# A change to a kernel

A Trainium2 kernel in raw Bass. Each change is traced through the code before it is run; then its result is given, and at the end why.

## The inputs

The reference program's inputs, by name, type and shape:

~~~text
r_dense_features: float32 [512, 128]
ids: int32 [512, 26]
tbl_0: float32 [1000, 128]
tbl_1: float32 [1000, 128]
tbl_2: float32 [125000, 128]
tbl_3: float32 [1000, 128]
tbl_4: float32 [12500, 128]
tbl_5: float32 [12500, 128]
tbl_6: float32 [1000, 128]
tbl_7: float32 [1250, 128]
tbl_8: float32 [1000, 128]
tbl_9: float32 [12500, 128]
tbl_10: float32 [12500, 128]
tbl_11: float32 [1000, 128]
tbl_12: float32 [1000, 128]
tbl_13: float32 [1250, 128]
tbl_14: float32 [1000, 128]
tbl_15: float32 [1000, 128]
tbl_16: float32 [1000, 128]
tbl_17: float32 [12500, 128]
tbl_18: float32 [1000, 128]
tbl_19: float32 [12500, 128]
tbl_20: float32 [1000, 128]
tbl_21: float32 [1250, 128]
tbl_22: float32 [1250, 128]
tbl_23: float32 [1250, 128]
tbl_24: float32 [12500, 128]
tbl_25: float32 [1250, 128]
W_top1: float32 [607, 512]
b_top1: float32 [512]
W_top2: float32 [512, 256]
b_top2: float32 [256]
W_top3: float32 [256, 1]
~~~

## The kernel

This version passes the check below.

~~~python
from contextlib import ExitStack
import numpy as np
import concourse.bass as bass
from concourse import mybir
P = 128
QUAD = 32
BATCH, DIM, SPARSE = 512, 128, 26
FEATS = SPARSE + 1
TILES = BATCH // P
SLOTS = P // 4
HID1, HID2 = 512, 256
N1, N2 = HID1 // P, HID2 // P
COLS = FEATS - 1
CHUNKS = -(-COLS // 4)
BANK = 512
SLOTS_PER_BANK = 16
GROUP = 4
ONEHOT_TABLES = (0, 1, 3, 6, 8)
ONEHOTS = len(ONEHOT_TABLES)
ROWS = 1000
RCHUNKS = 8
RPARTS = ROWS // RCHUNKS
DVE_CHUNKS = 6
DVE_STEP = 3
FIELD_AT = [0] + [1 + n for n in ONEHOT_TABLES] + [1 + n for n in range(SPARSE) if n not in ONEHOT_TABLES]
GATHERED = list(range(1 + ONEHOTS, FEATS))
GROUPS = [[g for g in range(4 * c + 1, 4 * c + 5) if g in GATHERED] for c in range(CHUNKS)]
GROUPS = [group for group in GROUPS if group]
LAST = TILES - 1
LAST_CUT = 5
STAGES = [(t, 0, CHUNKS) for t in range(LAST)] + [(LAST, 0, LAST_CUT), (LAST, LAST_CUT, CHUNKS)]
BESIDE = (3, 0, 0, 2)
AFTER_LOOKUP = [(), (0, 1), (2,), (3,), ()]
L1_AFTER, L3_AFTER = 1, 3
def last_position(c1):
    return min(4 * c1, COLS)
def copies(stage):
    _, c0, c1 = STAGES[stage]
    return 2 * min(4, last_position(c1) - 4 * c0)
def copies_done(stage):
    return sum(copies(u) for u in range(stage + 1))
def groups_of_stage(stage):
    t, c0, c1 = STAGES[stage]
    return [g for g, group in enumerate(GROUPS) if 4 * c0 < group[-1] <= last_position(c1)]
def chunk_rows(c):
    return QUAD * (min(4, COLS - 4 * c) - 1) + FEATS - 1
def tower(nc, dense, ids, oh_ids, tables, w_inter, w_dense, b1, w2, b2, w3, out):
    fp32, fp32r, i32 = mybir.dt.float32, mybir.dt.float32r, mybir.dt.int32
    ALU, ACT = mybir.AluOpType, mybir.ActivationFunctionType
    with ExitStack() as ctx:
        def sb(name, shape, dt=fp32):
            return ctx.enter_context(nc.sbuf_tensor(name, shape, dt))
        def pb(name, cols):
            return ctx.enter_context(nc.psum_tensor(name, [P, cols], fp32))
        def sem(name):
            return ctx.enter_context(nc.semaphore(name))
        ids_sb = sb("ids_sb", [P, TILES * SPARSE], i32)
        oh_ids_rows = sb("oh_ids_rows", [ONEHOTS, BATCH], i32)
        oh_ids_r = sb("oh_ids_r", [ONEHOTS, BATCH], fp32r)
        row_pick = sb("row_pick", [ONEHOTS, ONEHOTS, RPARTS], fp32r)
        oh_ids_sb = sb("oh_ids_sb", [RPARTS, ONEHOTS, BATCH], i32)
        rowno_i = sb("rowno_i", [RPARTS, RCHUNKS], i32)
        rowno = sb("rowno", [RPARTS, RCHUNKS])
        minus_rowno = sb("minus_rowno", [RPARTS, RCHUNKS])
        id_off = sb("id_off", [RPARTS, BATCH])
        table_sb = sb("table_sb", [RPARTS, 3, RCHUNKS * DIM])
        table_hi = sb("table_hi", [RPARTS, 2, RCHUNKS * DIM], fp32r)
        table_lo = sb("table_lo", [RPARTS, 2, RCHUNKS * DIM], fp32r)
        onehot = sb("onehot", [RPARTS, RCHUNKS, BATCH], fp32r)
        dense_sb = sb("dense_sb", [P, TILES, DIM])
        gathered = sb("gathered", [P, TILES, len(GATHERED), DIM])
        featT = sb("featT", [P, BATCH, FEATS])
        zT = sb("zT", [P, CHUNKS, BATCH])
        w_inter_sb = sb("w_inter_sb", [P, CHUNKS, HID1])
        w_dense_sb = sb("w_dense_sb", [P, 2, HID1])
        w_dsum = sb("w_dsum", [P, HID1])
        w2_sb = sb("w2_sb", [P, N1, HID2])
        w3_sb = sb("w3_sb", [P, N2])
        b1_sb = sb("b1_sb", [P, N1])
        b2_sb = sb("b2_sb", [P, N2])
        h1 = sb("h1", [P, N1, P])
        h2 = sb("h2", [P, N2, P])
        y_sb = sb("y_sb", [1, BATCH])
        ident = sb("ident", [P, P])
        fill_ps = [pb(f"fill_ps{i}", BANK) for i in range(2)]
        gram_ps = [pb(f"gram_ps{i}", 2 * BANK) for i in range(2)]
        h1_ps = pb("h1_ps", BANK)
        h2_ps = pb("h2_ps", BANK)
        ids_in = sem("ids_in")
        dense_in = sem("dense_in")
        table_in = [sem(f"table_in{k}") for k in range(ONEHOTS)]
        oh_ids_in = [sem(f"oh_ids_in{i}") for i in range(2)]
        oh_rows_in = sem("oh_rows_in")
        oh_rows_ready = sem("oh_rows_ready")
        row_pick_ready = sem("row_pick_ready")
        rowno_int = sem("rowno_int")
        minus_ready = sem("minus_ready")
        rowno_ready = sem("rowno_ready")
        hi_ready = sem("hi_ready")
        lo_ready = sem("lo_ready")
        ids_psum = sem("ids_psum")
        onehot_dve = sem("onehot_dve")
        onehot_act = sem("onehot_act")
        id_off_ready = sem("id_off_ready")
        onehot_used = sem("onehot_used")
        lookup_read = sem("lookup_read")
        w_inter_in = sem("w_inter_in")
        w_dense_in = sem("w_dense_in")
        w2_in = sem("w2_in")
        small_in = sem("small_in")
        rows_in = [[sem(f"rows_in{t}_{g}") for g in range(len(GROUPS))] for t in range(TILES)]
        ident_zero = sem("ident_zero")
        ident_ready = sem("ident_ready")
        zT_zeroed = sem("zT_zeroed")
        dsum_ready = sem("dsum_ready")
        filled = [sem(f"filled{i}") for i in range(2)]
        fill_read = [sem(f"fill_read{i}") for i in range(2)]
        gram_ready = sem("gram_ready")
        z_dve = sem("z_dve")
        z_act = sem("z_act")
        h1_psum = sem("h1_psum")
        h1_ready = sem("h1_ready")
        h1_act = sem("h1_act")
        h2_psum = sem("h2_psum")
        h2_ready = sem("h2_ready")
        y_psum = sem("y_psum")
        y_ready = sem("y_ready")
        out_done = sem("out_done")
        block = ctx.enter_context(nc.Block())
        def fill_no(t, g):
            return 1 + t * len(GROUPS) + g
        def dve_reads(t, g):
            return fill_no(t, g) % 2 == 0 and not transposed_early(t, g)
        def fills_of_bank(bank, upto):
            return (upto - bank + 1) // 2
        def transposed(n):
            return n // 2 + 1
        def lookup_ps(k):
            return gram_ps[k % 2][:, 0:BATCH]
        def group_source(bank, g):
            n = len(GROUPS[g])
            return fill_ps[bank][:, 0:n * P].rearrange("d (f b) -> d b f", f=n)
        def group_target(t, g):
            first = GROUPS[g][0]
            return featT[:, t * P:(t + 1) * P, first:first + len(GROUPS[g])]
        def z_source(stage, j, q):
            _, c0, c1 = STAGES[stage]
            rows = last_position(c1)
            view = gram_ps[stage % 2][QUAD * j:QUAD * j + rows, :].rearrange("i (k w) -> i k w", k=2)
            view = view[:, :, 0:SLOTS_PER_BANK * COLS].rearrange("i k (s g) -> i k s g", g=COLS)
            return view[:, :, :, 4 * c0 + q:rows:4].rearrange("i k s c -> i c k s")
        def z_target(stage, j, q):
            t, c0, c1 = STAGES[stage]
            rows = last_position(c1)
            c1 = c0 + len(range(4 * c0 + q, rows, 4))
            b0 = t * P + j * SLOTS
            return zT[QUAD * q:QUAD * q + rows, c0:c1, b0:b0 + SLOTS].rearrange("i c (k s) -> i c k s", k=2)
        def transposed_early(t, g):
            return t == 0 and any(g in groups for groups in AFTER_LOOKUP)
        def quadrants(stage):
            return range(copies(stage) // 2)
        def layer1_ps(t, n):
            if t == LAST and n >= N1 // 2:
                return gram_ps[len(STAGES) % 2][:, (n - N1 // 2) * P:(n - N1 // 2 + 1) * P]
            return h1_ps[:, n * P:(n + 1) * P]
        def oh_ids_ps(k):
            return (h1_ps, h2_ps)[k % 2][0:RPARTS, :]
        @block.sync
        def _(sp):
            def load_table(k):
                if k >= 3:
                    sp.wait_ge(hi_ready, k - 2)
                    sp.wait_ge(lo_ready, k - 2)
                rows = tables[ONEHOT_TABLES[k]].rearrange("(p c) d -> p (c d)", c=RCHUNKS)
                sp.dma_start(table_sb[:, k % 3, :], rows).then_inc(table_in[k], 16)
            sp.dma_start(ids_sb[:, :], ids).then_inc(ids_in, 16)
            load_table(0)
            sp.dma_start(oh_ids_sb[:, 0, :], oh_ids[0].partition_broadcast(RPARTS)).then_inc(oh_ids_in[0], 16)
            load_table(1)
            sp.dma_start(oh_ids_sb[:, 1:, :], oh_ids[1:].partition_broadcast(RPARTS)).then_inc(oh_ids_in[1], 16)
            sp.dma_start(dense_sb[:, :, :], dense.rearrange("(t p) d -> p t d", p=P)).then_inc(dense_in, 16)
            for k in range(2, ONEHOTS):
                load_table(k)
            sp.dma_start(w_dense_sb[:, :, :], w_dense).then_inc(w_dense_in, 16)
            sp.dma_start(w_inter_sb[:, :, :], w_inter).then_inc(w_inter_in, 16)
            sp.dma_start(w2_sb[:, :, :], w2.rearrange("(k p) n -> p k n", p=P)).then_inc(w2_in, 16)
            sp.dma_start(w3_sb[:, :], w3).then_inc(small_in, 16)
            sp.dma_start(b1_sb[:, :], b1).then_inc(small_in, 16)
            sp.dma_start(b2_sb[:, :], b2).then_inc(small_in, 16)
            sp.wait_ge(y_ready, TILES)
            sp.dma_start(out.rearrange("b a -> a b"), y_sb[:, :]).then_inc(out_done, 16)
            sp.wait_ge(out_done, 16)
        @block.gpsimd
        def _(pool):
            pool.memset(ident[:, :], 0.0).then_inc(ident_zero, 1)
            pool.iota(rowno_i[:, :], pattern=[[1, RCHUNKS]], base=0, channel_multiplier=RCHUNKS) \
                .then_inc(rowno_int, 1)
            pool.wait_ge(ident_zero, 1)
            pool.affine_select(out=ident[:, :], in_=ident[:, :], compare_op=ALU.not_equal, fill=1.0,
                               base=0, pattern=[[-1, P]], channel_multiplier=1).then_inc(ident_ready, 1)
            pool.wait_ge(ids_in, 16)
            for t in range(TILES):
                for g, group in enumerate(GROUPS):
                    for pos in group:
                        table = FIELD_AT[pos] - 1
                        col = t * SPARSE + table
                        pool.indirect_dma_start(
                            out=gathered[:, t, pos - GATHERED[0], :], out_offset=None, in_=tables[table],
                            in_offset=bass.IndirectOffsetOnAxis(ap=ids_sb[:, col:col + 1], axis=0),
                        ).then_inc(rows_in[t][g], 16)
        @block.scalar
        def _(act):
            act.dma_start(oh_ids_rows[:, :], oh_ids).then_inc(oh_rows_in, 16)
            def onehot_to_featT(k):
                act.wait_ge(onehot_used, RCHUNKS * (k + 1))
                nc.scalar.activation(featT[:, :, 1 + k], lookup_ps(k), ACT.Copy).then_inc(lookup_read, 1)
            def fill_to_featT(t, g):
                n = fill_no(t, g)
                if not dve_reads(t, g):
                    act.wait_ge(filled[n % 2], transposed(n))
                    nc.scalar.activation(group_target(t, g), group_source(n % 2, g), ACT.Copy) \
                        .then_inc(fill_read[n % 2], 1)
            def products_to_zT(stage):
                act.wait_ge(gram_ready, stage + 1)
                for j in (2, 3):
                    for q in quadrants(stage):
                        nc.scalar.activation(z_target(stage, j, q), z_source(stage, j, q), ACT.Copy) \
                            .then_inc(z_act, 1)
            def hidden1_last_half():
                act.wait_ge(h1_psum, LAST + 2)
                for n in range(N1 // 2, N1):
                    nc.scalar.activation(h1[:, n, :], layer1_ps(LAST, n), ACT.Relu, bias=b1_sb[:, n:n + 1]) \
                        .then_inc(h1_act, 1)
            def hidden2(t):
                act.wait_ge(h2_psum, t + 1)
                for n in range(N2):
                    nc.scalar.activation(h2[:, n, :], h2_ps[:, n * P:(n + 1) * P], ACT.Relu,
                                         bias=b2_sb[:, n:n + 1]).then_inc(h2_ready, 1)
            def high_parts(k):
                act.wait_ge(table_in[k], 16)
                if k >= 2:
                    act.wait_ge(onehot_used, RCHUNKS * (k - 1))
                nc.scalar.activation(table_hi[:, k % 2, :], table_sb[:, k % 3, :], ACT.Copy).then_inc(hi_ready, 1)
            act.wait_ge(rowno_int, 1)
            nc.scalar.activation(minus_rowno[:, :], rowno_i[:, :], ACT.Copy, scale=-1.0).then_inc(minus_ready, 1)
            act.wait_ge(oh_rows_in, 16)
            nc.scalar.activation(oh_ids_r[:, :], oh_ids_rows[:, :], ACT.Copy).then_inc(oh_rows_ready, 1)
            high_parts(0)
            act.wait_ge(minus_ready, 1)
            for k in range(ONEHOTS):
                act.wait_ge(oh_ids_in[min(k, 1)], 16)
                for c in range(DVE_CHUNKS, RCHUNKS):
                    done = k * (RCHUNKS - DVE_CHUNKS) + c - DVE_CHUNKS
                    if done:
                        act.wait_ge(onehot_act, done)
                    nc.scalar.activation(id_off[:, :], oh_ids_sb[:, k, :], ACT.Abs,
                                         bias=minus_rowno[:, c:c + 1]).then_inc(id_off_ready, 1)
                    if k > 0:
                        act.wait_ge(onehot_used, RCHUNKS * (k - 1) + c + 1)
                    act.wait_ge(id_off_ready, done + 1)
                    nc.scalar.activation(onehot[:, c, :], id_off[:, :], ACT.Relu, bias=1.0, scale=-1.0) \
                        .then_inc(onehot_act, 1)
                if k + 1 < ONEHOTS:
                    high_parts(k + 1)
                if k == 1:
                    act.wait_ge(filled[0], 1)
                    nc.scalar.activation(featT[:, :, 0], fill_ps[0][:, :], ACT.Copy).then_inc(fill_read[0], 1)
                if k >= 1:
                    onehot_to_featT(k - 1)
                    for g in AFTER_LOOKUP[k - 1]:
                        fill_to_featT(0, g)
            onehot_to_featT(ONEHOTS - 1)
            for g in AFTER_LOOKUP[ONEHOTS - 1]:
                fill_to_featT(0, g)
            act.wait_ge(small_in, 48)
            act.wait_ge(zT_zeroed, 2)
            for stage, (t, c0, c1) in enumerate(STAGES):
                for g in groups_of_stage(stage):
                    if not transposed_early(t, g):
                        fill_to_featT(t, g)
                products_to_zT(stage)
                if t > 0 and c0 == 0:
                    hidden2(t - 1)
            hidden1_last_half()
            hidden2(LAST)
        @block.vector
        def _(dve):
            def fill_to_featT(t, g):
                n = fill_no(t, g)
                if dve_reads(t, g):
                    dve.wait_ge(filled[0], transposed(n))
                    nc.vector.tensor_copy(group_target(t, g), group_source(0, g)).then_inc(fill_read[0], 1)
            def products_to_zT(stage):
                dve.wait_ge(gram_ready, stage + 1)
                for j in (0, 1):
                    for q in quadrants(stage):
                        nc.vector.tensor_copy(z_target(stage, j, q), z_source(stage, j, q)).then_inc(z_dve, 1)
            def hidden1(t):
                dve.wait_ge(h1_psum, t + 1)
                for n in range(N1 // 2 if t == LAST else N1):
                    nc.vector.tensor_scalar(h1[:, n, :], layer1_ps(t, n), b1_sb[:, n:n + 1], 0.0,
                                            ALU.add, ALU.max).then_inc(h1_ready, 1)
            def scores(t):
                dve.wait_ge(y_psum, t + 1)
                nc.vector.tensor_copy(y_sb[0:1, t * P:(t + 1) * P], h2_ps[0:1, N2 * P:(N2 + 1) * P]) \
                    .then_inc(y_ready, 1)
            nc.vector.memset(zT[:, :, 0:LAST * P], 0.0).then_inc(zT_zeroed, 1)
            dve.wait_ge(ident_ready, 1)
            of_pick = [ONEHOTS, ONEHOTS, RPARTS]
            nc.vector.tensor_copy(row_pick[:, :, :], ident[0:ONEHOTS, 0:ONEHOTS].unsqueeze(2).to_broadcast(of_pick)) \
                .then_inc(row_pick_ready, 1)
            dve.wait_ge(rowno_int, 1)
            nc.vector.tensor_copy(rowno[:, :], rowno_i[:, :]).then_inc(rowno_ready, 1)
            dve.wait_ge(rowno_ready, 1)
            for k in range(ONEHOTS):
                dve.wait_ge(ids_psum, k + 1)
                for c in range(0, DVE_CHUNKS, DVE_STEP):
                    if k > 0:
                        dve.wait_ge(onehot_used, RCHUNKS * (k - 1) + c + DVE_STEP)
                    of_step = [RPARTS, DVE_STEP, BATCH]
                    nc.vector.tensor_tensor(onehot[:, c:c + DVE_STEP, :],
                                            oh_ids_ps(k).unsqueeze(1).to_broadcast(of_step),
                                            rowno[:, c:c + DVE_STEP].unsqueeze(2).to_broadcast(of_step),
                                            ALU.is_equal).then_inc(onehot_dve, DVE_STEP)
                    if c == 0:
                        dve.wait_ge(hi_ready, k + 1)
                        nc.vector.tensor_tensor(table_lo[:, k % 2, :], table_sb[:, k % 3, :],
                                                table_hi[:, k % 2, :].bitcast(fp32), ALU.subtract) \
                            .then_inc(lo_ready, 1)
            nc.vector.memset(zT[:, :, LAST * P:], 0.0).then_inc(zT_zeroed, 1)
            dve.wait_ge(w_dense_in, 16)
            nc.vector.tensor_tensor(w_dsum[:, :], w_dense_sb[:, 0, :], w_dense_sb[:, 1, :], ALU.add) \
                .then_inc(dsum_ready, 1)
            dve.wait_ge(small_in, 48)
            dve.wait_ge(zT_zeroed, 2)
            for stage, (t, c0, c1) in enumerate(STAGES):
                for g in groups_of_stage(stage):
                    if not transposed_early(t, g):
                        fill_to_featT(t, g)
                    if t > 1 and g == L3_AFTER:
                        scores(t - 2)
                if t > 0 and c0 == 0:
                    hidden1(t - 1)
                products_to_zT(stage)
            scores(LAST - 1)
            hidden1(LAST)
            scores(LAST)
        @block.tensor
        def _(pe):
            def lookup(k):
                if k >= 2:
                    pe.wait_ge(lookup_read, k - 1)
                pe.wait_ge(lo_ready, k + 1)
                pe.wait_ge(hi_ready, k + 1)
                for c in range(RCHUNKS):
                    rows = slice(c * DIM, (c + 1) * DIM)
                    if c < DVE_CHUNKS:
                        pe.wait_ge(onehot_dve, DVE_CHUNKS * k + c + 1)
                    else:
                        pe.wait_ge(onehot_act, (RCHUNKS - DVE_CHUNKS) * k + c + 1 - DVE_CHUNKS)
                    nc.tensor.matmul(lookup_ps(k), table_hi[:, k % 2, rows], onehot[:, c, :],
                                     start=(c == 0), stop=False)
                    last = nc.tensor.matmul(lookup_ps(k), table_lo[:, k % 2, rows], onehot[:, c, :],
                                            start=False, stop=(c == RCHUNKS - 1))
                    last.then_inc(onehot_used, 1)
            def spread_ids(k):
                if k == 0:
                    pe.wait_ge(row_pick_ready, 1)
                    pe.wait_ge(oh_rows_ready, 1)
                if k >= 2:
                    pe.wait_ge(onehot_dve, DVE_CHUNKS * (k - 1))
                nc.tensor.matmul(oh_ids_ps(k), row_pick[:, k, :], oh_ids_r[:, :], start=True, stop=True) \
                    .then_inc(ids_psum, 1)
            def fill(t, g):
                n = fill_no(t, g)
                pe.wait_ge(rows_in[t][g], 16 * len(GROUPS[g]))
                if n >= 2:
                    pe.wait_ge(fill_read[n % 2], n // 2)
                for i, pos in enumerate(GROUPS[g]):
                    last = nc.tensor.transpose(fill_ps[n % 2][:, i * P:(i + 1) * P],
                                               gathered[:, t, pos - GATHERED[0], :], ident[:, :])
                last.then_inc(filled[n % 2], 1)
            def fills_in_featT(upto):
                for bank in range(2):
                    pe.wait_ge(fill_read[bank], fills_of_bank(bank, upto))
            def products_start(stage):
                t, c0, c1 = STAGES[stage]
                fills_in_featT(fill_no(t, groups_of_stage(stage)[-1]) + 1)
                if stage == 0:
                    pe.wait_ge(lookup_read, ONEHOTS)
                if stage >= 2:
                    pe.wait_ge(z_dve, copies_done(stage - 2))
                    pe.wait_ge(z_act, copies_done(stage - 2))
            def products(stage, part):
                t, c0, c1 = STAGES[stage]
                rows, first = last_position(c1), 4 * c0
                for s in range(part * SLOTS // N1, (part + 1) * SLOTS // N1):
                    col = BANK * (s // SLOTS_PER_BANK) + COLS * (s % SLOTS_PER_BANK)
                    for j in range(4):
                        b = t * P + j * SLOTS + s
                        last = nc.tensor.matmul(
                            gram_ps[stage % 2][QUAD * j:QUAD * j + rows, col + first:col + rows],
                            featT[:, b, 0:rows], featT[:, b, 1 + first:1 + rows], start=True, stop=True)
                if part == N1 - 1:
                    last.then_inc(gram_ready, 1)
            def layer1_start(stage):
                t, c0, c1 = STAGES[stage]
                if stage == 0:
                    pe.wait_ge(dsum_ready, 1)
                    pe.wait_ge(w_inter_in, 16)
                pe.wait_ge(z_dve, copies_done(stage))
                pe.wait_ge(z_act, copies_done(stage))
                if t > 0 and c0 == 0:
                    pe.wait_ge(h1_ready, N1 * t)
            def layer1(stage, n):
                t, c0, c1 = STAGES[stage]
                tile = slice(t * P, (t + 1) * P)
                units = slice(n * P, (n + 1) * P)
                if c0 == 0:
                    nc.tensor.matmul(layer1_ps(t, n), w_dsum[:, units], featT[:, tile, 0],
                                     start=(n == 0 or (t == LAST and n == N1 // 2)),
                                     stop=False, skip_group_check=True)
                for c in range(c0, c1):
                    k = chunk_rows(c)
                    last = nc.tensor.matmul(layer1_ps(t, n), w_inter_sb[0:k, c, units], zT[0:k, c, tile],
                                            start=False, stop=(c == CHUNKS - 1), skip_group_check=True)
                if c1 == CHUNKS and (n == N1 - 1 or (t == LAST and n == N1 // 2 - 1)):
                    last.then_inc(h1_psum, 1)
            def layer1_before(stage):
                layer1_start(stage)
                for n in range(N1 - BESIDE[stage]):
                    layer1(stage, n)
            def layer2(t):
                if t == 0:
                    pe.wait_ge(w2_in, 16)
                if t > 0:
                    pe.wait_ge(y_ready, t)
                for half in range(2):
                    if half == 0 or t < LAST:
                        pe.wait_ge(h1_ready, N1 * t + (half + 1) * N1 // 2)
                    else:
                        pe.wait_ge(h1_act, N1 // 2)
                    for n in range(N2):
                        for k in range(half * N1 // 2, (half + 1) * N1 // 2):
                            last = nc.tensor.matmul(h2_ps[:, n * P:(n + 1) * P], w2_sb[:, k, n * P:(n + 1) * P],
                                                    h1[:, k, :], start=(n == 0 and k == 0), stop=(k == N1 - 1),
                                                    skip_group_check=True)
                last.then_inc(h2_psum, 1)
            def layer3(t):
                if t == 0:
                    pe.wait_ge(small_in, 48)
                pe.wait_ge(h2_ready, N2 * (t + 1))
                for k in range(N2):
                    last = nc.tensor.matmul(h2_ps[0:1, N2 * P:(N2 + 1) * P], w3_sb[:, k:k + 1], h2[:, k, :],
                                            start=(k == 0), stop=(k == N2 - 1))
                last.then_inc(y_psum, 1)
            spread_ids(0)
            for k in range(ONEHOTS):
                if k + 1 < ONEHOTS:
                    spread_ids(k + 1)
                lookup(k)
                if k == 0:
                    pe.wait_ge(ident_ready, 1)
                    pe.wait_ge(dense_in, 16)
                    for t in range(TILES):
                        last = nc.tensor.transpose(fill_ps[0][:, t * P:(t + 1) * P], dense_sb[:, t, :], ident[:, :])
                    last.then_inc(filled[0], 1)
                for g in AFTER_LOOKUP[k]:
                    fill(0, g)
            for stage, (t, c0, c1) in enumerate(STAGES):
                for g in groups_of_stage(stage):
                    if not transposed_early(t, g):
                        fill(t, g)
                    if t > 0 and g == L1_AFTER:
                        layer1_before(stage - 1)
                    if t > 1 and g == L3_AFTER:
                        layer3(t - 2)
                if t == LAST and c0 > 0:
                    layer1_before(stage - 1)
                products_start(stage)
                for part in range(N1):
                    if stage > 0 and part >= N1 - BESIDE[stage - 1]:
                        layer1(stage - 1, part)
                    products(stage, part)
                if t > 0 and c0 == 0:
                    layer2(t - 1)
            layer3(LAST - 1)
            layer1_start(len(STAGES) - 1)
            for n in range(N1):
                layer1(len(STAGES) - 1, n)
            layer2(LAST)
            layer3(LAST)
def first_layer_layout(w1):
    w = np.zeros((P, CHUNKS, HID1), w1.dtype)
    for g in range(1, FEATS):
        c, q = divmod(g - 1, 4)
        for i in range(g):
            lo, hi = sorted((FIELD_AT[i], FIELD_AT[g]))
            pair = lo * FEATS - lo * (lo + 1) // 2 + (hi - lo - 1)
            w[QUAD * q + i, c] = w1[DIM + pair]
    return w
def kernel(**inputs):
    import numpy as _np
    import concourse.bacc as _bacc
    from concourse import mybir as _mybir
    from concourse.bass_utils import run_bass_kernel_spmd as _run
    arr = {k: _np.ascontiguousarray(v) for k, v in inputs.items()}
    w1 = arr["W_top1"]
    data = {
        "dense": arr["r_dense_features"],
        "ids": _np.ascontiguousarray(arr["ids"].reshape(TILES, P, SPARSE).transpose(1, 0, 2).reshape(P, -1)),
        **{f"tbl_{n}": arr[f"tbl_{n}"] for n in range(SPARSE)},
        "oh_ids": _np.ascontiguousarray(arr["ids"][:, list(ONEHOT_TABLES)].T),
        "w_inter": first_layer_layout(w1),
        "w_dense": _np.ascontiguousarray(_np.stack([w1[:DIM], w1[-DIM:]], axis=1)),
        "b1": _np.ascontiguousarray(arr["b_top1"].reshape(N1, P).T),
        "w2": arr["W_top2"],
        "b2": _np.ascontiguousarray(arr["b_top2"].reshape(N2, P).T),
        "w3": _np.ascontiguousarray(arr["W_top3"].reshape(N2, P).T),
    }
    nc = _bacc.Bacc("TRN2", target_bir_lowering=False, num_devices=1)
    ap = {k: nc.dram_tensor(k, v.shape, _mybir.dt.from_np(v.dtype), kind="ExternalInput").ap()
          for k, v in data.items()}
    out = nc.dram_tensor("scores", (BATCH, 1), _mybir.dt.float32, kind="ExternalOutput").ap()
    tower(nc, ap["dense"], ap["ids"], ap["oh_ids"], [ap[f"tbl_{n}"] for n in range(SPARSE)], ap["w_inter"], ap["w_dense"],
          ap["b1"], ap["w2"], ap["b2"], ap["w3"], out)
    r = _run(nc, [data], core_ids=[0])
    return r.results[0]["scores"]
~~~

## The check

Each version is built for the chip and then run in the instruction-level simulator with its race detector on. The run must end, and the outputs must be finite and agree with the reference within bounds. A version can fail by a data race, a semaphore race, a deadlock, NaN or inf, wrong values, a read of memory that it has not written, or a refusal by the build. The simulator fills memory that was never written with NaN and refuses most reads of bytes that still belong to an earlier tile.

## Change 1, to the kernel above

~~~diff
--- before.py
+++ after.py
@@ -15,11 +15,14 @@
 BANK = 512
 SLOTS_PER_BANK = 16
 GROUP = 4
-ONEHOT_TABLES = (0, 1, 3, 6, 8)
+ONEHOT_TABLES = (0, 1, 3, 6, 8, 11, 12, 14, 15, 16)
 ONEHOTS = len(ONEHOT_TABLES)
 ROWS = 1000
 RCHUNKS = 8
-RPARTS = ROWS // RCHUNKS
+PADDED = P * RCHUNKS
+RAW_BUFS = 3
+ROW_BUFS = 3
+SPLIT_BUFS = 3
 DVE_CHUNKS = 6
 DVE_STEP = 3
 FIELD_AT = [0] + [1 + n for n in ONEHOT_TABLES] + [1 + n for n in range(SPARSE) if n not in ONEHOT_TABLES]
@@ -30,7 +33,9 @@
 LAST_CUT = 5
 STAGES = [(t, 0, CHUNKS) for t in range(LAST)] + [(LAST, 0, LAST_CUT), (LAST, LAST_CUT, CHUNKS)]
 BESIDE = (3, 0, 0, 2)
-AFTER_LOOKUP = [(), (0, 1), (2,), (3,), ()]
+AFTER_LOOKUP = [[(0, 0), (0, 1)], [(0, 2)], [(0, 3), (0, 4)], [(1, 0)], [(1, 1)], [(1, 2)], [(1, 3), (1, 4)],
+                [(2, 0)], [(2, 1)], [(2, 2)]]
+EARLY = [fill for fills in AFTER_LOOKUP for fill in fills]
 L1_AFTER, L3_AFTER = 1, 3
 def last_position(c1):
     return min(4 * c1, COLS)
@@ -57,23 +62,22 @@
         ids_sb = sb("ids_sb", [P, TILES * SPARSE], i32)
         oh_ids_rows = sb("oh_ids_rows", [ONEHOTS, BATCH], i32)
         oh_ids_r = sb("oh_ids_r", [ONEHOTS, BATCH], fp32r)
-        row_pick = sb("row_pick", [ONEHOTS, ONEHOTS, RPARTS], fp32r)
-        oh_ids_sb = sb("oh_ids_sb", [RPARTS, ONEHOTS, BATCH], i32)
-        rowno_i = sb("rowno_i", [RPARTS, RCHUNKS], i32)
-        rowno = sb("rowno", [RPARTS, RCHUNKS])
-        minus_rowno = sb("minus_rowno", [RPARTS, RCHUNKS])
-        id_off = sb("id_off", [RPARTS, BATCH])
-        table_sb = sb("table_sb", [RPARTS, 3, RCHUNKS * DIM])
-        table_hi = sb("table_hi", [RPARTS, 2, RCHUNKS * DIM], fp32r)
-        table_lo = sb("table_lo", [RPARTS, 2, RCHUNKS * DIM], fp32r)
-        onehot = sb("onehot", [RPARTS, RCHUNKS, BATCH], fp32r)
+        row_pick = sb("row_pick", [ONEHOTS, ONEHOTS, P], fp32r)
+        rowno_i = sb("rowno_i", [P, RCHUNKS], i32)
+        rowno = sb("rowno", [P, RCHUNKS])
+        minus_rowno = sb("minus_rowno", [P, RCHUNKS])
+        id_off = sb("id_off", [P, RCHUNKS - DVE_CHUNKS, BATCH])
+        table_sb = sb("table_sb", [P, RAW_BUFS, RCHUNKS * DIM])
+        table_hi = sb("table_hi", [P, SPLIT_BUFS, RCHUNKS * DIM], fp32r)
+        table_lo = sb("table_lo", [P, SPLIT_BUFS, RCHUNKS * DIM], fp32r)
+        onehot = sb("onehot", [P, 2, RCHUNKS, BATCH], fp32r)
         dense_sb = sb("dense_sb", [P, TILES, DIM])
-        gathered = sb("gathered", [P, TILES, len(GATHERED), DIM])
+        gathered = sb("gathered", [P, ROW_BUFS, len(GATHERED), DIM])
         featT = sb("featT", [P, BATCH, FEATS])
+        denseT = sb("denseT", [P, BATCH])
         zT = sb("zT", [P, CHUNKS, BATCH])
         w_inter_sb = sb("w_inter_sb", [P, CHUNKS, HID1])
         w_dense_sb = sb("w_dense_sb", [P, 2, HID1])
-        w_dsum = sb("w_dsum", [P, HID1])
         w2_sb = sb("w2_sb", [P, N1, HID2])
         w3_sb = sb("w3_sb", [P, N2])
         b1_sb = sb("b1_sb", [P, N1])
@@ -89,7 +93,6 @@
         ids_in = sem("ids_in")
         dense_in = sem("dense_in")
         table_in = [sem(f"table_in{k}") for k in range(ONEHOTS)]
-        oh_ids_in = [sem(f"oh_ids_in{i}") for i in range(2)]
         oh_rows_in = sem("oh_rows_in")
         oh_rows_ready = sem("oh_rows_ready")
         row_pick_ready = sem("row_pick_ready")
@@ -113,6 +116,7 @@
         ident_ready = sem("ident_ready")
         zT_zeroed = sem("zT_zeroed")
         dsum_ready = sem("dsum_ready")
+        denseT_ready = sem("denseT_ready")
         filled = [sem(f"filled{i}") for i in range(2)]
         fill_read = [sem(f"fill_read{i}") for i in range(2)]
         gram_ready = sem("gram_ready")
@@ -130,13 +134,15 @@
         def fill_no(t, g):
             return 1 + t * len(GROUPS) + g
         def dve_reads(t, g):
-            return fill_no(t, g) % 2 == 0 and not transposed_early(t, g)
+            return fill_no(t, g) % 2 == 0
         def fills_of_bank(bank, upto):
             return (upto - bank + 1) // 2
         def transposed(n):
             return n // 2 + 1
         def lookup_ps(k):
-            return gram_ps[k % 2][:, 0:BATCH]
+            return gram_ps[k // 2 % 2][:, k % 2 * BANK:k % 2 * BANK + BATCH]
+        def lookup_pair(pair):
+            return gram_ps[pair % 2][:, :].rearrange("d (f b) -> d b f", f=2)
         def group_source(bank, g):
             n = len(GROUPS[g])
             return fill_ps[bank][:, 0:n * P].rearrange("d (f b) -> d b f", f=n)
@@ -156,7 +162,7 @@
             b0 = t * P + j * SLOTS
             return zT[QUAD * q:QUAD * q + rows, c0:c1, b0:b0 + SLOTS].rearrange("i c (k s) -> i c k s", k=2)
         def transposed_early(t, g):
-            return t == 0 and any(g in groups for groups in AFTER_LOOKUP)
+            return (t, g) in EARLY
         def quadrants(stage):
             return range(copies(stage) // 2)
         def layer1_ps(t, n):
@@ -164,29 +170,29 @@
                 return gram_ps[len(STAGES) % 2][:, (n - N1 // 2) * P:(n - N1 // 2 + 1) * P]
             return h1_ps[:, n * P:(n + 1) * P]
         def oh_ids_ps(k):
-            return (h1_ps, h2_ps)[k % 2][0:RPARTS, :]
+            return (h1_ps, h2_ps)[k % 2][:, :]
         @block.sync
         def _(sp):
             def load_table(k):
-                if k >= 3:
-                    sp.wait_ge(hi_ready, k - 2)
-                    sp.wait_ge(lo_ready, k - 2)
+                if k >= RAW_BUFS:
+                    sp.wait_ge(hi_ready, k - RAW_BUFS + 1)
+                    sp.wait_ge(lo_ready, k - RAW_BUFS + 1)
                 rows = tables[ONEHOT_TABLES[k]].rearrange("(p c) d -> p (c d)", c=RCHUNKS)
-                sp.dma_start(table_sb[:, k % 3, :], rows).then_inc(table_in[k], 16)
+                sp.dma_start(table_sb[:, k % RAW_BUFS, :], rows).then_inc(table_in[k], 16)
             sp.dma_start(ids_sb[:, :], ids).then_inc(ids_in, 16)
             load_table(0)
-            sp.dma_start(oh_ids_sb[:, 0, :], oh_ids[0].partition_broadcast(RPARTS)).then_inc(oh_ids_in[0], 16)
             load_table(1)
-            sp.dma_start(oh_ids_sb[:, 1:, :], oh_ids[1:].partition_broadcast(RPARTS)).then_inc(oh_ids_in[1], 16)
             sp.dma_start(dense_sb[:, :, :], dense.rearrange("(t p) d -> p t d", p=P)).then_inc(dense_in, 16)
-            for k in range(2, ONEHOTS):
+            for k in range(2, 7):
                 load_table(k)
             sp.dma_start(w_dense_sb[:, :, :], w_dense).then_inc(w_dense_in, 16)
-            sp.dma_start(w_inter_sb[:, :, :], w_inter).then_inc(w_inter_in, 16)
-            sp.dma_start(w2_sb[:, :, :], w2.rearrange("(k p) n -> p k n", p=P)).then_inc(w2_in, 16)
             sp.dma_start(w3_sb[:, :], w3).then_inc(small_in, 16)
             sp.dma_start(b1_sb[:, :], b1).then_inc(small_in, 16)
             sp.dma_start(b2_sb[:, :], b2).then_inc(small_in, 16)
+            for k in range(7, ONEHOTS):
+                load_table(k)
+            sp.dma_start(w_inter_sb[:, :, :], w_inter).then_inc(w_inter_in, 16)
+            sp.dma_start(w2_sb[:, :, :], w2.rearrange("(k p) n -> p k n", p=P)).then_inc(w2_in, 16)
             sp.wait_ge(y_ready, TILES)
             sp.dma_start(out.rearrange("b a -> a b"), y_sb[:, :]).then_inc(out_done, 16)
             sp.wait_ge(out_done, 16)
@@ -200,20 +206,24 @@
                                base=0, pattern=[[-1, P]], channel_multiplier=1).then_inc(ident_ready, 1)
             pool.wait_ge(ids_in, 16)
             for t in range(TILES):
+                if t >= ROW_BUFS:
+                    for bank in range(2):
+                        pool.wait_ge(filled[bank], fills_of_bank(bank, fill_no(t - ROW_BUFS, len(GROUPS) - 1) + 1))
                 for g, group in enumerate(GROUPS):
                     for pos in group:
                         table = FIELD_AT[pos] - 1
                         col = t * SPARSE + table
                         pool.indirect_dma_start(
-                            out=gathered[:, t, pos - GATHERED[0], :], out_offset=None, in_=tables[table],
+                            out=gathered[:, t % ROW_BUFS, pos - GATHERED[0], :], out_offset=None, in_=tables[table],
                             in_offset=bass.IndirectOffsetOnAxis(ap=ids_sb[:, col:col + 1], axis=0),
                         ).then_inc(rows_in[t][g], 16)
         @block.scalar
         def _(act):
             act.dma_start(oh_ids_rows[:, :], oh_ids).then_inc(oh_rows_in, 16)
-            def onehot_to_featT(k):
-                act.wait_ge(onehot_used, RCHUNKS * (k + 1))
-                nc.scalar.activation(featT[:, :, 1 + k], lookup_ps(k), ACT.Copy).then_inc(lookup_read, 1)
+            def pair_to_featT(pair):
+                act.wait_ge(onehot_used, RCHUNKS * 2 * (pair + 1))
+                nc.scalar.activation(featT[:, :, 1 + 2 * pair:3 + 2 * pair], lookup_pair(pair), ACT.Copy) \
+                    .then_inc(lookup_read, 2)
             def fill_to_featT(t, g):
                 n = fill_no(t, g)
                 if not dve_reads(t, g):
@@ -238,9 +248,9 @@
                                          bias=b2_sb[:, n:n + 1]).then_inc(h2_ready, 1)
             def high_parts(k):
                 act.wait_ge(table_in[k], 16)
-                if k >= 2:
-                    act.wait_ge(onehot_used, RCHUNKS * (k - 1))
-                nc.scalar.activation(table_hi[:, k % 2, :], table_sb[:, k % 3, :], ACT.Copy).then_inc(hi_ready, 1)
+                if k >= SPLIT_BUFS:
+                    act.wait_ge(onehot_used, RCHUNKS * (k - SPLIT_BUFS + 1))
+                nc.scalar.activation(table_hi[:, k % SPLIT_BUFS, :], table_sb[:, k % RAW_BUFS, :], ACT.Copy).then_inc(hi_ready, 1)
             act.wait_ge(rowno_int, 1)
             nc.scalar.activation(minus_rowno[:, :], rowno_i[:, :], ACT.Copy, scale=-1.0).then_inc(minus_ready, 1)
             act.wait_ge(oh_rows_in, 16)
@@ -248,30 +258,32 @@
             high_parts(0)
             act.wait_ge(minus_ready, 1)
             for k in range(ONEHOTS):
-                act.wait_ge(oh_ids_in[min(k, 1)], 16)
+                act.wait_ge(ids_psum, k + 1)
+                if k >= 1:
+                    act.wait_ge(onehot_act, (RCHUNKS - DVE_CHUNKS) * k)
                 for c in range(DVE_CHUNKS, RCHUNKS):
-                    done = k * (RCHUNKS - DVE_CHUNKS) + c - DVE_CHUNKS
-                    if done:
-                        act.wait_ge(onehot_act, done)
-                    nc.scalar.activation(id_off[:, :], oh_ids_sb[:, k, :], ACT.Abs,
+                    nc.scalar.activation(id_off[:, c - DVE_CHUNKS, :], oh_ids_ps(k), ACT.Abs,
                                          bias=minus_rowno[:, c:c + 1]).then_inc(id_off_ready, 1)
-                    if k > 0:
-                        act.wait_ge(onehot_used, RCHUNKS * (k - 1) + c + 1)
-                    act.wait_ge(id_off_ready, done + 1)
-                    nc.scalar.activation(onehot[:, c, :], id_off[:, :], ACT.Relu, bias=1.0, scale=-1.0) \
-                        .then_inc(onehot_act, 1)
+                if k >= 2:
+                    act.wait_ge(onehot_used, RCHUNKS * (k - 1))
+                act.wait_ge(id_off_ready, (RCHUNKS - DVE_CHUNKS) * (k + 1))
+                nc.scalar.activation(onehot[:, k % 2, DVE_CHUNKS:, :], id_off[:, :, :], ACT.Relu, bias=1.0, scale=-1.0) \
+                    .then_inc(onehot_act, RCHUNKS - DVE_CHUNKS)
                 if k + 1 < ONEHOTS:
                     high_parts(k + 1)
-                if k == 1:
+                if k == 2:
                     act.wait_ge(filled[0], 1)
+                    nc.scalar.activation(denseT[:, :], fill_ps[0][:, :], ACT.Copy).then_inc(denseT_ready, 1)
                     nc.scalar.activation(featT[:, :, 0], fill_ps[0][:, :], ACT.Copy).then_inc(fill_read[0], 1)
-                if k >= 1:
-                    onehot_to_featT(k - 1)
-                    for g in AFTER_LOOKUP[k - 1]:
-                        fill_to_featT(0, g)
-            onehot_to_featT(ONEHOTS - 1)
-            for g in AFTER_LOOKUP[ONEHOTS - 1]:
-                fill_to_featT(0, g)
+                if k >= 2 and k % 2 == 0:
+                    pair_to_featT(k // 2 - 1)
+                if k >= 2:
+                    for t, g in AFTER_LOOKUP[k - 2]:
+                        fill_to_featT(t, g)
+            for k in (ONEHOTS - 2, ONEHOTS - 1):
+                for t, g in AFTER_LOOKUP[k]:
+                    fill_to_featT(t, g)
+            pair_to_featT(ONEHOTS // 2 - 1)
             act.wait_ge(small_in, 48)
             act.wait_ge(zT_zeroed, 2)
             for stage, (t, c0, c1) in enumerate(STAGES):
@@ -306,7 +318,7 @@
                     .then_inc(y_ready, 1)
             nc.vector.memset(zT[:, :, 0:LAST * P], 0.0).then_inc(zT_zeroed, 1)
             dve.wait_ge(ident_ready, 1)
-            of_pick = [ONEHOTS, ONEHOTS, RPARTS]
+            of_pick = [ONEHOTS, ONEHOTS, P]
             nc.vector.tensor_copy(row_pick[:, :, :], ident[0:ONEHOTS, 0:ONEHOTS].unsqueeze(2).to_broadcast(of_pick)) \
                 .then_inc(row_pick_ready, 1)
             dve.wait_ge(rowno_int, 1)
@@ -314,22 +326,26 @@
             dve.wait_ge(rowno_ready, 1)
             for k in range(ONEHOTS):
                 dve.wait_ge(ids_psum, k + 1)
+                if k >= 2:
+                    dve.wait_ge(onehot_used, RCHUNKS * (k - 1))
                 for c in range(0, DVE_CHUNKS, DVE_STEP):
-                    if k > 0:
-                        dve.wait_ge(onehot_used, RCHUNKS * (k - 1) + c + DVE_STEP)
-                    of_step = [RPARTS, DVE_STEP, BATCH]
-                    nc.vector.tensor_tensor(onehot[:, c:c + DVE_STEP, :],
+                    of_step = [P, DVE_STEP, BATCH]
+                    nc.vector.tensor_tensor(onehot[:, k % 2, c:c + DVE_STEP, :],
                                             oh_ids_ps(k).unsqueeze(1).to_broadcast(of_step),
                                             rowno[:, c:c + DVE_STEP].unsqueeze(2).to_broadcast(of_step),
                                             ALU.is_equal).then_inc(onehot_dve, DVE_STEP)
-                    if c == 0:
-                        dve.wait_ge(hi_ready, k + 1)
-                        nc.vector.tensor_tensor(table_lo[:, k % 2, :], table_sb[:, k % 3, :],
-                                                table_hi[:, k % 2, :].bitcast(fp32), ALU.subtract) \
-                            .then_inc(lo_ready, 1)
+                dve.wait_ge(hi_ready, k + 1)
+                nc.vector.tensor_tensor(table_lo[:, k % SPLIT_BUFS, :], table_sb[:, k % RAW_BUFS, :],
+                                        table_hi[:, k % SPLIT_BUFS, :].bitcast(fp32), ALU.subtract).then_inc(lo_ready, 1)
+                if k >= 2:
+                    for t, g in AFTER_LOOKUP[k - 2]:
+                        fill_to_featT(t, g)
+            for k in (ONEHOTS - 2, ONEHOTS - 1):
+                for t, g in AFTER_LOOKUP[k]:
+                    fill_to_featT(t, g)
             nc.vector.memset(zT[:, :, LAST * P:], 0.0).then_inc(zT_zeroed, 1)
             dve.wait_ge(w_dense_in, 16)
-            nc.vector.tensor_tensor(w_dsum[:, :], w_dense_sb[:, 0, :], w_dense_sb[:, 1, :], ALU.add) \
+            nc.vector.tensor_tensor(w_dense_sb[:, 0, :], w_dense_sb[:, 0, :], w_dense_sb[:, 1, :], ALU.add) \
                 .then_inc(dsum_ready, 1)
             dve.wait_ge(small_in, 48)
             dve.wait_ge(zT_zeroed, 2)
@@ -348,8 +364,8 @@
         @block.tensor
         def _(pe):
             def lookup(k):
-                if k >= 2:
-                    pe.wait_ge(lookup_read, k - 1)
+                if k >= 4:
+                    pe.wait_ge(lookup_read, k // 2 * 2 - 2)
                 pe.wait_ge(lo_ready, k + 1)
                 pe.wait_ge(hi_ready, k + 1)
                 for c in range(RCHUNKS):
@@ -357,10 +373,10 @@
                     if c < DVE_CHUNKS:
                         pe.wait_ge(onehot_dve, DVE_CHUNKS * k + c + 1)
                     else:
-                        pe.wait_ge(onehot_act, (RCHUNKS - DVE_CHUNKS) * k + c + 1 - DVE_CHUNKS)
-                    nc.tensor.matmul(lookup_ps(k), table_hi[:, k % 2, rows], onehot[:, c, :],
+                        pe.wait_ge(onehot_act, (RCHUNKS - DVE_CHUNKS) * (k + 1))
+                    nc.tensor.matmul(lookup_ps(k), table_hi[:, k % SPLIT_BUFS, rows], onehot[:, k % 2, c, :],
                                      start=(c == 0), stop=False)
-                    last = nc.tensor.matmul(lookup_ps(k), table_lo[:, k % 2, rows], onehot[:, c, :],
+                    last = nc.tensor.matmul(lookup_ps(k), table_lo[:, k % SPLIT_BUFS, rows], onehot[:, k % 2, c, :],
                                             start=False, stop=(c == RCHUNKS - 1))
                     last.then_inc(onehot_used, 1)
             def spread_ids(k):
@@ -369,6 +385,7 @@
                     pe.wait_ge(oh_rows_ready, 1)
                 if k >= 2:
                     pe.wait_ge(onehot_dve, DVE_CHUNKS * (k - 1))
+                    pe.wait_ge(id_off_ready, (RCHUNKS - DVE_CHUNKS) * (k - 1))
                 nc.tensor.matmul(oh_ids_ps(k), row_pick[:, k, :], oh_ids_r[:, :], start=True, stop=True) \
                     .then_inc(ids_psum, 1)
             def fill(t, g):
@@ -378,7 +395,7 @@
                     pe.wait_ge(fill_read[n % 2], n // 2)
                 for i, pos in enumerate(GROUPS[g]):
                     last = nc.tensor.transpose(fill_ps[n % 2][:, i * P:(i + 1) * P],
-                                               gathered[:, t, pos - GATHERED[0], :], ident[:, :])
+                                               gathered[:, t % ROW_BUFS, pos - GATHERED[0], :], ident[:, :])
                 last.then_inc(filled[n % 2], 1)
             def fills_in_featT(upto):
                 for bank in range(2):
@@ -407,6 +424,7 @@
                 t, c0, c1 = STAGES[stage]
                 if stage == 0:
                     pe.wait_ge(dsum_ready, 1)
+                    pe.wait_ge(denseT_ready, 1)
                     pe.wait_ge(w_inter_in, 16)
                 pe.wait_ge(z_dve, copies_done(stage))
                 pe.wait_ge(z_act, copies_done(stage))
@@ -417,7 +435,7 @@
                 tile = slice(t * P, (t + 1) * P)
                 units = slice(n * P, (n + 1) * P)
                 if c0 == 0:
-                    nc.tensor.matmul(layer1_ps(t, n), w_dsum[:, units], featT[:, tile, 0],
+                    nc.tensor.matmul(layer1_ps(t, n), w_dense_sb[:, 0, units], denseT[:, tile],
                                      start=(n == 0 or (t == LAST and n == N1 // 2)),
                                      stop=False, skip_group_check=True)
                 for c in range(c0, c1):
@@ -455,18 +473,19 @@
                                             start=(k == 0), stop=(k == N2 - 1))
                 last.then_inc(y_psum, 1)
             spread_ids(0)
+            spread_ids(1)
             for k in range(ONEHOTS):
-                if k + 1 < ONEHOTS:
-                    spread_ids(k + 1)
                 lookup(k)
+                if k + 2 < ONEHOTS:
+                    spread_ids(k + 2)
                 if k == 0:
                     pe.wait_ge(ident_ready, 1)
                     pe.wait_ge(dense_in, 16)
                     for t in range(TILES):
                         last = nc.tensor.transpose(fill_ps[0][:, t * P:(t + 1) * P], dense_sb[:, t, :], ident[:, :])
                     last.then_inc(filled[0], 1)
-                for g in AFTER_LOOKUP[k]:
-                    fill(0, g)
+                for t, g in AFTER_LOOKUP[k]:
+                    fill(t, g)
             for stage, (t, c0, c1) in enumerate(STAGES):
                 for g in groups_of_stage(stage):
                     if not transposed_early(t, g):
@@ -509,7 +528,9 @@
     data = {
         "dense": arr["r_dense_features"],
         "ids": _np.ascontiguousarray(arr["ids"].reshape(TILES, P, SPARSE).transpose(1, 0, 2).reshape(P, -1)),
-        **{f"tbl_{n}": arr[f"tbl_{n}"] for n in range(SPARSE)},
+        **{f"tbl_{n}": arr[f"tbl_{n}"] for n in range(SPARSE) if n not in ONEHOT_TABLES},
+        **{f"tbl_{n}": _np.concatenate([arr[f"tbl_{n}"], _np.zeros((PADDED - ROWS, DIM), arr[f"tbl_{n}"].dtype)])
+           for n in ONEHOT_TABLES},
         "oh_ids": _np.ascontiguousarray(arr["ids"][:, list(ONEHOT_TABLES)].T),
         "w_inter": first_layer_layout(w1),
         "w_dense": _np.ascontiguousarray(_np.stack([w1[:DIM], w1[-DIM:]], axis=1)),
~~~

### Trace

1. The diff, hunk by hunk.
- Constants: `ONEHOT_TABLES` grows from 5 to 10. `RPARTS` goes, and `PADDED` and three buffer counts of 3 come in.
- `AFTER_LOOKUP` becomes lists of (t, g), with `EARLY`. `L1_AFTER, L3_AFTER = 1, 3` and `LAST_CUT = 5` stay.
- SBUF: `oh_ids_sb` and `w_dsum` go, `denseT` is new, `onehot` has two slots, `id_off` has two rows, and `gathered` has three slots.
- Semaphores: `oh_ids_in` goes and `denseT_ready` is new.
- Helpers: `dve_reads` takes every even fill. `lookup_ps` uses both banks of each `gram_ps`, and `oh_ids_ps` has 128 rows.
- Sync: table loads are reordered. Pool: t=3 gathers wait on `filled`.
- ACT: reads ids from PSUM, drains lookups in pairs, and writes `denseT`.
- DVE: new one-hot slots, early fills, and an in-place dense weight sum.
- PE: new waits, `spread_ids` two ahead, and layer 1 on `denseT`.
- Host: the ten one-hot tables are padded to 1024 rows.

2. Shapes. `GATHERED` is 11..26. `GROUPS` is [11,12], [13..16], [17..20], [21..24], [25,26]: five groups, with last positions 12, 16, 20, 24, 26. `ONEHOTS` of 5 gave six groups, with last positions 8, 12, 16, 20, 24, 26. `(p c) d` on 1024 rows gives p=128, matching `table_sb`.

3. Does SBUF fit? In bytes per partition: ids 416, id rows 4096, `row_pick` 5120, row numbers 96, `id_off` 4096, three table buffers 36864, `onehot` 32768, `dense_sb` 2048, `gathered` 24576, `featT` 55296, `denseT` 2048, `zT` 14336, `w_inter_sb` 14336, `w_dense_sb` 4096, `w2_sb` 4096, small weights 32, `h1` 2048, `h2` 1024, `y_sb` 2048, `ident` 512. The total is 209952. The Trainium skill's SBUF page gives about 208 KiB usable, 212992, so roughly 3 KB remains. PSUM is still 2+4+2 = 8 banks.

4. Can the lookup phase stall?
- First trips: PE does spreads 0 and 1, lookup 0, spread 2, the dense transposes, and fills n=1 and n=2. Fill 2 waits `fill_read[0]` >= 1, which ACT gives at k=2 before `pair_to_featT(0)`. ACT's k=2 needs `ids_psum` 3 and `onehot_used` 8, both already issued.
- Middle, k=4: `lookup_read` >= 2 comes from pair 0. Fill n=7 needs `fill_read[1]` >= 3, meaning n=1,3,5. ACT reads n=5 at k=4 after pair 1, which needs `onehot_used` 32 from lookup 3.
- Last: fill n=13 needs `fill_read[1]` >= 6. ACT reads n=11 at k=9, whose `onehot_used` 64 comes from lookup 7. Pair 4 needs 80, met after lookup 9.
- Every trip advances.

5. Is gathered slot 0 reused too soon? For t=3 Pool waits `fills_of_bank(bank, 6)`, which is 3 and 3. `filled[0]` reaches 3 at n=4 and `filled[1]` reaches 3 at n=5. All t=0 transposes precede these on PE, and the skill's TensorE page has matmuls completing in program order. Closed.

6. Who protects the split buffers? `high_parts(3)` waits `onehot_used` 8, the end of lookup 0, before rewriting slot 0. `load_table(3)` waits `hi_ready` 1 and `lo_ready` 1. One-hot slot 0 at k=2 waits `onehot_used` 8 on both writers. `id_off` is rewritten after `onehot_act` 2k. `spread_ids(2)` waits DVE 6 and `id_off_ready` 2. The overwrites are covered.

7. Do ACT and DVE meet in one PSUM bank? Both wait `ids_psum` k+1, then ACT runs `Abs` and DVE runs `is_equal` on `oh_ids_ps(k)`, all partitions. Nothing orders the two reads. The skill's PSUM page counts reads against reads by two engines in one bank and quadrant as a collision. No bytes are written by either, so a detector that needs a write would be silent. This remains a possible B, dependent on overlap and on what the detector counts.

8. Layer 1 operands. `denseT` is written by ACT before `denseT_ready`, and `layer1_start(0)` waits for it. The in-place sum in `w_dense_sb[:, 0, :]` uses identical input and output positions, and `dsum_ready` guards the PE read. Both are written before use.

9. Which stage now holds g=3? `groups_of_stage` keeps groups with `4 * c0 < group[-1] <= last_position(c1)`. Stages 0 to 2 hold g=0..4. Stage 3 is (3, 0, 5), limit 20: g=0,1,2. Stage 4 is (3, 5, 7), range 20 to 26: g=3,4. Under the six-group layout stage 3 held g=0,1,2,3. The meaning of `L3_AFTER = 3` has therefore shifted.

10. Follow `layer3` on PE, guarded by `if t > 1 and g == L3_AFTER`.
- Stage 2: g=3 runs `layer3(0)`, so `y_psum` is 1. DVE at the same g runs `scores(0)`, so `y_ready` is 1. `layer2(1)` then waits `y_ready` >= 1, which is met.
- Stage 3: g=0,1,2 never equals 3, so `layer3(1)` is not issued. After the products, `if t > 0 and c0 == 0: layer2(t - 1)` runs `layer2(2)`, whose first line is `pe.wait_ge(y_ready, t)` with t=2.
- `y_ready` 2 comes only from DVE's `scores(1)`. It sits at g=3 of DVE's stage 4 and waits `y_psum` >= 2. That increment belongs to `layer3(1)`, at g=3 of PE's stage 4, behind the waiting `layer2(2)`.

11. Could another increment raise `y_ready` to 2? The only `then_inc(y_ready, 1)` is in `scores`. Calls before DVE's stage 4 are just `scores(0)`; `scores(LAST - 1)` comes after the stage loop. The value stays 1. PE waits on DVE and DVE on a later PE instruction, independently of timing.

12. Does L1_AFTER suffer likewise? g=1 lies in stages 1, 2 and 3, and stage 4 calls `layer1_before(3)` explicitly, so layer 1 keeps its place.

13. Weighing. The circular wait of step 10 is met on every schedule. The shared id bank of step 7 would come earlier in time, but depends on read-read conflicts being reported. The forecast is a deadlock in stage 3 at `layer2(2)`.

Verdict before the run: it deadlocks (chance of passing: 2 in 100).

### Result

The version failed with a data race.

~~~text
PsumBankConflict: PSUM bank conflict (core 0): DVE READ(h1_ps) and the earlier Activation READ(h1_ps) both use PSUM bank 6, partitions 0-31, and nothing orders them: the earlier instruction is Activation instruction #6 and engine DVE is only synchronized with Activation instructions through #3.
Prior Instruction I-302 : ACT Activation out=[dt.float32@id_off_set+512:[[1024, 128], [1, 512]]] in=[dt.float32@h1_ps_set:[[512, 128], [1, 512]], dt.float32@minus_rowno_set+7:[[8, 128], [1, 1]], 1, 0] func=ActivationFunctionType.Abs  update:S[id_off_ready]++1
Current Instruction I-496 : DVE TensorTensor out=[dt.float32r@onehot_set:[[8192, 128], [1, 1536]]] in=[dt.float32@h1_ps_set:[[512, 128], [0, 3], [1, 512]], dt.float32@rowno_set:[[8, 128], [1, 3], [0, 512]]] op=AluOpType.is_equal  update:S[onehot_dve]+=3
~~~

## Trying a fix

Step 7 found this: the message's `Abs` (Activation #6) and `is_equal` (DVE) both read `h1_ps`, bank 6, partitions 0-31, with DVE synchronized only through Activation #3. ACT must wait for DVE's id reads. Steps 9-11's hidden circular wait also needs `L3_AFTER` inside stage 3.

~~~diff
--- before.py
+++ after.py
@@ -37,5 +37,5 @@
                 [(2, 0)], [(2, 1)], [(2, 2)]]
 EARLY = [fill for fills in AFTER_LOOKUP for fill in fills]
-L1_AFTER, L3_AFTER = 1, 3
+L1_AFTER, L3_AFTER = 1, 2
 def last_position(c1):
     return min(4 * c1, COLS)
@@ -260,4 +260,5 @@
             for k in range(ONEHOTS):
                 act.wait_ge(ids_psum, k + 1)
+                act.wait_ge(onehot_dve, DVE_CHUNKS * (k + 1))
                 if k >= 1:
                     act.wait_ge(onehot_act, (RCHUNKS - DVE_CHUNKS) * k)
~~~

At `onehot_dve` 6(k+1) both DVE reads of id bank k are over, so `Abs` follows them; while k + 2 is below `ONEHOTS`, DVE's next use of that bank follows through `spread_ids(k + 2)`, which waits `id_off_ready`. Those DVE reads need nothing from ACT's iteration k, so no circle forms. With `L3_AFTER` 2, `layer3(1)` and `scores(1)` precede `layer2(2)`. What remains is a fault the early stop hid, such as another bank pair or a count in the new fills. Chance of passing: 85 in 100.

The patched version passed the check.

The run confirms that the two edits together pass; neither was tested alone, so the `L3_AFTER` edit rests on the code, and the patched version was not run on a chip. The new wait cures the conflict by adding an order that was missing. It gives up the overlap of ACT's `Abs` with DVE's `is_equal` on one k. DVE could instead wait for `id_off_ready` before `is_equal`.

## Why change 1 failed

The deciding rule is in the message and in the Trainium skill's PSUM page: two engines on one bank and quadrant must be ordered, reads against reads included. That page measured error 1004 and mostly wrong data on trn2 for overlapping ScalarE and VectorE reads, so a run on a chip can go wrong too. In the kernel before the change ACT took its ids from `oh_ids_sb` in SBUF, and only DVE read the PSUM copy.

The trace in hindsight. Step 7 found the exact pair and the rule, then weakened it: "a detector that needs a write would be silent". Nothing printed says that the detector needs a write, and the result reports this read-read PSUM bank conflict as a data race. Step 13 then ranked it below the deadlock as something that "depends on read-read conflicts being reported". The missing order is certain at k=0. `ids_psum` reaches 1 once and releases both engines, long before stage 3, so it is also met first.

The circular wait in step 10 agrees with the code: stage 3 holds g=0,1,2, so `layer3(1)` falls behind `layer2(2)`, which waits for `y_ready` 2. The first run stopped earlier, so that deadlock was never run. The patched version ran to the end with `layer3(1)` and `scores(1)` moved to g=2 of stage 3, ahead of `layer2(2)`. The byte sum in step 3 and the counts in steps 4 to 6 hold on recount.

To carry over. When a change makes a second engine read or write a PSUM bank and quadrant that another engine also uses, look for an order between the two accesses, even if both are reads, since a shared wait on the producer gives none. Rank such an unordered pair by where it is first met, ahead of a deadlock in a later stage.
